# A change to a kernel

A Trainium2 kernel in raw Bass. Each change is traced through the code before it is run; then its result is given, and at the end why.

## The inputs

From the reference program:

~~~python
kernel_name = 'mk_vit_tower_cls_d4_tok_img512_r4_323f3f'
~~~

The reference program's inputs, by name, type and shape:

~~~text
x: float32 [8, 1, 128, 128]
cls_tok: float32 [1, 1, 128]
L0_tok_W1_w: float32 [128, 256]
L0_tok_W1_b: float32 [128]
L0_tok_W1_sw: float32 [128, 256]
L0_tok_W1_sb: float32 [128]
L0_tok_W2_w: float32 [128, 256]
L0_tok_W2_b: float32 [128]
L0_tok_W2_sw: float32 [128, 256]
L0_tok_W2_sb: float32 [128]
L0_tok_W3_w: float32 [128, 128]
L0_tok_W3_b: float32 [128]
L0_tok_eps_in1: float32 [256]
L0_tok_eps_out1: float32 [128]
L0_tok_eps_in2: float32 [256]
L0_tok_eps_out2: float32 [128]
L0_attn_delta_w: float32 [128, 128]
L0_attn_qkv_w: float32 [128, 128]
L0_attn_g1: float32 [16]
L0_attn_g2: float32 [16]
L0_attn_g3: float32 [16]
L0_ffn_g1: float32 [128, 8]
L0_ffn_g2: float32 [8, 128, 8]
L0_ffn_W1: float32 [8, 8, 128, 256]
L0_ffn_b1: float32 [8, 8, 256]
L0_ffn_W2: float32 [8, 8, 256, 128]
L0_ffn_b2: float32 [8, 8, 128]
L1_attn_q_w: float32 [128, 128]
L1_attn_q_b: float32 [128]
L1_attn_q_g: float32 [128]
L1_attn_q_be: float32 [128]
L1_attn_q_m: float32 [128]
L1_attn_q_v: float32 [128]
L1_attn_k_w: float32 [128, 128]
L1_attn_k_b: float32 [128]
L1_attn_k_g: float32 [128]
L1_attn_k_be: float32 [128]
L1_attn_k_m: float32 [128]
L1_attn_k_v: float32 [128]
L1_attn_v_w: float32 [128, 128]
L1_attn_v_b: float32 [128]
L1_attn_v_g: float32 [128]
L1_attn_v_be: float32 [128]
L1_attn_v_m: float32 [128]
L1_attn_v_v: float32 [128]
L1_attn_p_w: float32 [128, 128]
L1_attn_p_b: float32 [128]
L1_attn_p_g: float32 [128]
L1_attn_p_be: float32 [128]
L1_attn_p_m: float32 [128]
L1_attn_p_v: float32 [128]
L1_attn_f1_w: float32 [512, 128]
L1_attn_f1_b: float32 [512]
L1_attn_f1_g: float32 [512]
L1_attn_f1_be: float32 [512]
L1_attn_f1_m: float32 [512]
L1_attn_f1_v: float32 [512]
L1_attn_f2_w: float32 [128, 512]
L1_attn_f2_b: float32 [128]
L1_attn_f2_g: float32 [128]
L1_attn_f2_be: float32 [128]
L1_attn_f2_m: float32 [128]
L1_attn_f2_v: float32 [128]
L1_ffn_W1: float32 [8, 128, 256]
L1_ffn_b1: float32 [8, 256]
L1_ffn_W2: float32 [8, 256, 128]
L1_ffn_b2: float32 [8, 128]
L1_ffn_Wg: float32 [128, 8]
L1_ffn_bg: float32 [8]
L2_attn_W_qkv: float32 [384, 128]
L2_attn_b_qkv: float32 [384]
L2_attn_W_out: float32 [128, 128]
L2_attn_b_out: float32 [128]
L2_ffn_ln_g: float32 [128]
L2_ffn_ln_b: float32 [128]
L2_ffn_w_r: float32 [8, 128]
L2_ffn_b_r: float32 [8]
L2_ffn_W1: float32 [8, 128, 512]
L2_ffn_b1: float32 [8, 512]
L2_ffn_W2: float32 [8, 512, 128]
L2_ffn_b2: float32 [8, 128]
L3_attn_W_qkv: float32 [128, 384]
L3_attn_b_qkv: float32 [384]
L3_attn_W_out: float32 [128, 128]
L3_attn_b_out: float32 [128]
L3_attn_decay_logits: float32 [8]
L3_attn_ln_g: float32 [128]
L3_attn_ln_b: float32 [128]
L3_ffn_gate_w: float32 [16, 128]
L3_ffn_expert_bias: float32 [16]
L3_ffn_shared_gate_up: float32 [256, 128]
L3_ffn_shared_down: float32 [128, 128]
L3_ffn_expert_gate_up: float32 [16, 256, 128]
L3_ffn_expert_down: float32 [16, 128, 128]
~~~

## The kernel

This version passes the check below. Parts that the changes do not touch are left out, as marked.

~~~python
from contextlib import ExitStack
import concourse.bass as bass
import numpy as np
from concourse import mybir
F32 = mybir.dt.float32
F32R = mybir.dt.float32r
BF16 = mybir.dt.bfloat16
ALU = mybir.AluOpType
ACT = mybir.ActivationFunctionType
AX = mybir.AxisListType.X
D = 128
B = 8
# ... lines 13 to 16 left out
N = B * T
HALF = N // 2
HB = B // 2
H = 8
HD = D // H
VW = HD + 1
TT = 104
NT = N // TT
# ... lines 25 to 27 left out
CONST_BLOCKS = [
    ("ident", D), ("mean", D), ("centre", D), ("blk_mean", D), ("blk_one", D), ("blk_kv", D), ("headmask", H),
    ("rev", 16), ("index", T), ("causal", T), ("pos", NPATCH), ("perm", 7 * D), ("eps", 2),
]
CONST_AT = {}
# ... lines 33 to 41 left out
COL = {name: i for i, name in enumerate(COLS)}
# ... lines 43 to 46 left out
MAT = {name: i for i, name in enumerate(MATS)}
MATS_FIRST = MAT["a1q"]
ROUTE_W = [72, 8, 8, 16]
ROUTE_AT = [0, 72, 80, 88]
ROUTES = sum(ROUTE_W)
class Moe:
    def __init__(self, layer, experts, hidden, unroll, gated):
        self.layer, self.E, self.U, self.gated = layer, experts, unroll, gated
        self.cols = 3 * hidden if gated else 2 * hidden + hidden // D
        self.I = experts // unroll
        self.n0 = self.k0 = self.i0 = 0
# ... lines 58 to 64 stand in the diff
MOES = [Moe(0, 64, 256, 4, False), Moe(1, 8, 256, 4, False), Moe(2, 8, 512, 4, False), Moe(3, 16, 128, 4, True)]
for _m, _next in zip(MOES, MOES[1:]):
    _next.n0, _next.k0, _next.i0 = _m.n0 + _m.E, _m.k0 + _m.E * _m.S, _m.i0 + _m.I
def tower(nc, patches, consts, cols_d, mats_d, route_d, rows_eo, bias_rows,
          w_moe, b2_moe, gate_rows, out):
    ctx = ExitStack()
    with ctx:
        def sb(name, shape, dt=F32):
            return ctx.enter_context(nc.sbuf_tensor(name, shape, dt))
        def sem(name):
            return ctx.enter_context(nc.semaphore(name))
        cst = sb("cst", [D, CONST_W])
        def const(name, k=None, w=None):
            at, width = CONST_AT[name]
            if k is not None:
                at, width = at + k * w, w
            return cst[:, at:at + width]
# ... lines 82 to 86 left out
        bias_bc = sb("bias_bc", [D, 32])
        h = sb("h", [D, N])
        xn = sb("xn", [D, N])
        hx = sb("hx", [D, N])
        lnv = sb("lnv", [D, N])
        sq = sb("sq", [D, N])
        rstd = sb("rstd", [D, N])
        t = [sb(f"t{i}", [D, N]) for i in range(10)]
        qm = sb("qm", [D, H, N])
# ... lines 96 to 121 left out
        gates = sb("gates", [TT, NT, 64])
        gT = sb("gT", [64, N])
        cb = sb("cb", [D, 4, N])
        ab = sb("ab", [D, 4, HALF])
        tb = sb("tb", [D, 2, HALF])
        gb = sb("gb", [D, 4, HALF])
        vs = sb("vs", [D, 2, N])
        def eb_of(b):
            return eb[:, b % 2] if b % 4 < 2 else vs[0:T, b % 2, :].rearrange("p (h n) -> p h n", h=H)
        aff = sb("aff", [TT, NT * 16])
        rings = [sb(f"w{m.layer}_sb", [D, m.U, m.cols]) for m in (MOES[0], MOES[2])]
        w_sb = [rings[0], rings[0], rings[1], rings[1]]
        xr = sb("xr", [D, 2, N], F32R)
        wr = sb("wr", [D, 2, 2, max(m.F for m in MOES)], F32R)
        ws_sb = sb("ws_sb", [D, 384])
        b2_sb = [sb(f"b2_{m.layer}", [m.E, D]) for m in MOES[:3]]
        wr_flat = wr[:, :, :, :].rearrange("p a b n -> p (a b n)")
        perm_r = wr_flat[:, 0:7 * D]
        vr = wr_flat[:, 7 * D:7 * D + 2 * N].rearrange("p (a n) -> p a n", a=2)
        PAIR = 2 * HD
# ... lines 142 to 145 left out
        ps = ctx.enter_context(nc.psum_tensor("ps", [D, 8, BANK], F32))
        def pair(k, rows=D):
            return ps[0:rows, 2 * k:2 * k + 2, 0:HALF]
        def two(ap):
            return ap.rearrange("p (a n) -> p a n", a=2)
# ... lines 151 to 154 left out
        noise wn_ready emb_g emb_gate emb_n emb_ng emb_clamped emb_e emb_x emb_proj h_ready
        ln_centred ln_squared ln_var ln_log ln_rstd ln_out ln_post x_split pool_ready gates_stored
        a0_w a0_n a0_qa a0_max a0_inv a0_wsum a0_sq a0_ms a0_log a0_rinv a0_q a0_vF a0_vT a0_vtok a0_scores a0_ea_in a0_eb_in a0_ea a0_eb a0_eT a0_eat a0_v2
        a0_y a0_ytok a0_yT a0_yF a0_out
        bn_std bn_ready a1_qkv a1_v a1_tr a1_ktok a1_vtok a1_kv a1_kvm a1_o a1_orelu a1_p a1_prelu a1_x1
        a1_f1 a1_h1 a1_f2 a1_y
        a2_qkv a2_in a2_prod a2_io a2_rin a2_rin_i a2_rin_o a2_ri a2_rI a2_ksplit a2_vsplit a2_perm a2_prod2 a2_hats a2_sig a2_einp a2_e a2_ks a2_qk a2_A a2_vw a2_vs a2_vse a2_t a2_acc a2_r a2_out
# ... lines 162 to 179 stand in the diff
                return
            eng.wait_ge(s, value)
        block = ctx.enter_context(nc.Block())
        def mat(name):
            return mats[:, MAT[name], :]
        def c_(name):
            return col[:, COL[name]:COL[name] + 1]
        @block.sync
        def _(sp):
            sp.dma_start(col[:, :], cols_d).then_inc(S["ld_noise"], 16)
            sp.dma_start(eo_rows[:, :, :], rows_eo.rearrange("(o a) n -> o a n", o=1).broadcast_to([D, 2, D])).then_inc(S["ld_noise"], 16)
# ... lines 191 to 196 left out
            sp.dma_start(bias_bc[:, :], bias_rows.rearrange("(o n) -> o n", o=1).broadcast_to([D, 32])).then_inc(S["ld_bias"], 16)
            sp.dma_start(mats[:, MATS_FIRST:, :], mats_d[:, MATS_FIRST:, :]).then_inc(S["ld_mat1"], 16)
            for m in MOES:
                L = m.layer
                def load(i, u):
                    e = i * m.U + u + (1 if m.gated else 0)
                    if L > 0 and isinstance(i, int) and i == 0:
                        prev = MOES[L - 1]
                        sp.wait_ge(X["g_used"], prev.k0 + (prev.E - prev.U + u + 1) * prev.S)
                    if not (isinstance(i, int) and i == 0):
                        sp.wait_ge(X["g_used"], ((i - 1) * m.U + u + 1) * m.S + m.k0)
                    src = w_moe[L][e] if isinstance(e, int) else w_moe[L][bass.ds(e, 1)].rearrange("o p n -> p (o n)")
                    sp.dma_start(w_sb[L][:, u, 0:m.cols], src).then_inc(w_loaded[u], 16)
                def load_gates(i, u):
                    sp.dma_start(cb[:, u, :], gate_rows[bass.ds(i * m.U + u + m.n0, 1), :].broadcast_to([D, N])
                                 ).then_inc(gates_loaded[u], 16)
                if m.gated:
                    sp.dma_start(ws_sb[:, :], w_moe[L][0]).then_inc(S["ld_shared"], 16)
                for u in range(m.U):
                    load(0, u)
                sp.wait_ge(rt["rows"], L + 1)
                sp.dma_start(gate_rows[m.n0:m.n0 + m.E, :], gT[0:m.E, :]).then_inc(S["gates_stored"], 16)
                sp.wait_ge(S["gates_stored"], 16 * (L + 1))
# ... lines 220 to 230 left out
            sp.wait_ge(S["h_ready"], 20)
# ... lines 232 to 234 left out
        def _(pe):
            def mm(o, lhsT, rhs, start=True, stop=True, **kw):
                return nc.tensor.matmul(o, lhsT, rhs, start=start, stop=stop, **kw)
            def full(k, lhsT, src, start=True, stop=True):
                for a in range(2):
                    last = mm(ps[:, 2 * k + a, 0:HALF], lhsT, src[:, a * HALF:(a + 1) * HALF], start, stop)
                return last
            def halves(k, lhsT, src, ready):
                for a in range(2):
                    mm(ps[:, 2 * k + a, 0:HALF], lhsT, src[:, a * HALF:(a + 1) * HALF]).then_inc(ready, 1)
            def ln(k, src, ready, value):
                for a in range(2):
                    pe.wait_ge(ready, value - 1 + a)
                    mm(ps[:, a, 0:HALF], const("centre"), src[:, a * HALF:(a + 1) * HALF]).then_inc(S["ln_centred"], 1)
                for a in range(2):
                    pe.wait_ge(S["ln_squared"], 2 * k + a + 1)
                    mm(ps[:, 2 + a, 0:HALF], const("mean"), sq[:, a * HALF:(a + 1) * HALF]).then_inc(S["ln_var"], 1)
# ... lines 252 to 258 left out
            for a in range(2):
                pe.wait_ge(S["emb_x"], a + 1)
                mm(ps[:, 4 + a, 0:HP], mat("w3"), t[4][:, a * HP:(a + 1) * HP]).then_inc(S["emb_proj"], 1)
# ... lines 262 to 266 left out
            for a in range(2):
                pe.wait_ge(S["a0_sq"], a + 1)
                mm(ps[:, 2 + a, 0:HALF], const("blk_mean"), sq[:, a * HALF:(a + 1) * HALF]).then_inc(S["a0_ms"], 1)
# ... lines 270 to 276 left out
            def scores_ij(b):
                wait(pe, S["a0_ea_in"], b)
# ... lines 279 to 287 left out
            def turn(b):
                pe.wait_ge(S["a0_ea"], b + 1)
                wait(pe, S["a0_eat"], b)
                for hh in range(H):
                    last = nc.tensor.transpose(ps[0:T, 4 + hh // 4, (hh % 4) * T:(hh % 4 + 1) * T],
                                               ea[:, b % 2, hh, :], const("ident")[0:T, 0:T])
                last.then_inc(S["a0_eT"], 1)
            def weigh(b):
                pe.wait_ge(S["a0_eat"], b + 1)
                wait(pe, S["a0_ytok"], b - 1)
                for hh in range(H):
                    mm(ps[0:T, 6 + b % 2, hh * VW:(hh + 1) * VW], eat[:, b % 2, hh, :], vtok[:, b, hh, :])
                pe.wait_ge(S["a0_v2"], b + 1)
                for hh in range(H):
                    last = mm(ps[0:T, 6 + b % 2, H * VW + hh * HD:H * VW + (hh + 1) * HD],
# ... lines 303 to 305 left out
            for b in range(-2, B):
# ... lines 307 to 313 left out
                if b + 2 < B:
                    wait(pe, S["a0_eb_in"], b + 2)
# ... lines 316 to 318 left out
            def to_features(done, ready):
                for b in range(B):
                    pe.wait_ge(done, b + 1)
                    last = nc.tensor.transpose(ps[:, b // HB, (b % HB) * T:(b % HB + 1) * T], ytok[:, b, :],
                                               const("ident")[0:T, 0:T])
                last.then_inc(ready, 1)
            to_features(S["a0_ytok"], S["a0_yT"])
            pe.wait_ge(S["a0_yF"], 1)
            halves(1, mat("a0q"), t[3], S["a0_out"])
            def route(m, src, res_src):
                w, at = ROUTE_W[m.layer], ROUTE_AT[m.layer]
                for k in range(NT):
# ... lines 331 to 369 stand in the diff
                    at = 2 * D if m.gated else (m.C + c) * D
                    pe.wait_ge(X["g_ready"], k + 1)
                    mm(ps[:, 6 + a, 0:HALF], W[:, u, at:at + D], gb[:, m.slot(u, s), :], False, final and m.gated).then_inc(X["g_used"], 1)
                AHEAD = 2
                def body(i, final):
# ... lines 375 to 389 stand in the diff
                        body(i, False)
                body(m.I - 1, True)
                if not m.gated:
                    if L == 0:
                        pe.wait_ge(S["ld_bias"], 5 * 16)
                    for a in range(2):
                        mm(ps[:, 6 + a, 0:HALF], b2_sb[L][:, :], gT[0:m.E, a * HALF:(a + 1) * HALF],
                           False, True).then_inc(moe_done, 1)
            def open_sum(m, src, res_src):
                full(3, const("ident"), res_src, True, False)
                if m.gated:
                    pe.wait_ge(S["ld_shared"], 16)
                    for a in range(2):
                        for j in range(2):
                            last = mm(ps[:, 2 + 2 * a + j, 0:HALF], ws_sb[:, j * D:(j + 1) * D], src[:, a * HALF:(a + 1) * HALF])
                        last.then_inc(rt["shared_h"], 1)
            ln(1, h, S["h_ready"], 4)
            pe.wait_ge(S["ln_out"], 4)
            pe.wait_ge(S["ld_bias"], 5 * 16)
            route(MOES[0], xn, h)
            experts(MOES[0], xn)
            ln(2, h, S["h_ready"], 6)
            pe.wait_ge(S["ln_out"], 6)
            pe.wait_ge(S["ld_mat1"], 16)
            def half_mm(bank, lhsT, src, a, start=True, stop=True):
                return mm(ps[:, bank, 0:HALF], lhsT, src[:, a * HALF:(a + 1) * HALF], start, stop)
            for a in range(2):
                for k, name in enumerate(("a1q", "a1k", "a1v")):
                    half_mm(2 * k + a, mat(name), xn, a).then_inc(S["a1_qkv"], 1)
            for a in range(2):
                for k in range(2):
                    pe.wait_ge(S["a1_v"], 3 * a + 2 + k)
                    for c in range(HB):
                        last = nc.tensor.transpose(ps[0:T, 2 * k + a, c * D:(c + 1) * D],
                                                   t[1 + k][:, (a * HB + c) * T:(a * HB + c + 1) * T], const("ident"))
# ... lines 425 to 473 left out
            for j in range(2):
                for a in range(2):
                    pe.wait_ge(S["a2_prod2"], 2 * j + a + 1)
                    half_mm(4 + 2 * j + a, const("blk_one"), t[3 + j], a).then_inc(S["a2_hats"], 1)
# ... lines 478 to 483 left out
            full(1, const("blk_one"), t[3]).then_inc(S["a2_A"], 1)
            pe.wait_ge(S["a2_ksplit"], 2)
            pe.wait_ge(S["a2_perm"], 1)
            shifted(0, 1, xr).then_inc(S["a2_ks"], 1)
            pe.wait_ge(S["a2_sig"], 2)
            shifted(2, 2, xr).then_inc(S["a2_ks"], 1)
            for dlt in range(1, H):
                pe.wait_ge(S["a2_vsplit"], 2)
                wait(pe, S["a2_vse"], dlt - 1)
# ... lines 493 to 495 left out
                full(1, const("blk_one"), t[3 + dlt % 2]).then_inc(S["a2_A"], 1)
                if dlt + 2 < H:
                    shifted(2 * ((dlt + 1) % 2), dlt + 2, xr).then_inc(S["a2_ks"], 1)
# ... lines 499 to 503 left out
            pe.wait_ge(S["h_ready"], 14)
# ... lines 505 to 508 left out
            for k, name in ((1, "a3k"), (0, "a3q"), (2, "a3v")):
                full(k, mat(name), xn).then_inc(S["a3_qkv"], 1)
# ... lines 511 to 516 left out
            def scores3(b):
# ... lines 518 to 520 left out
                wait(pe, S["a3_att"], b - 1)
# ... lines 522 to 527 left out
            for b in range(B):
                if b + 1 < B:
                    scores3(b + 1)
                if b < 2:
                    pe.wait_ge(S["a3_qkc"], 1)
                    wait(pe, S["a3_den_out"], b)
                    mm(ps[:, 7, 0:HALF], const("blk_one"), t[4][:, b * HALF:(b + 1) * HALF]).then_inc(S["a3_den"], 1)
# ... lines 535 to 539 left out
                for hh in range(H):
                    rows = slice(hh // 2 * PAIR, hh // 2 * PAIR + PAIR)
# ... lines 542 to 544 left out
            for a in range(2):
                pe.wait_ge(S["a3_yF"], a + 1)
                mm(ps[:, 4 + a, 0:HALF], mat("a3o"), t[3][:, a * HALF:(a + 1) * HALF]).then_inc(S["a3_out"], 1)
# ... lines 548 to 553 left out
        def _(act):
            def fn(o, i, f, **kw):
                return nc.scalar.activation(o, i, f, **kw)
# ... lines 557 to 560 left out
            def ln(k):
# ... lines 562 to 564 left out
                for a in range(2):
                    act.wait_ge(S["ln_var"], 2 * k + a + 1)
                    fn(half(lnv, a), ps[:, 2 + a, 0:HALF], ACT.Ln, bias=eps_ln).then_inc(S["ln_log"], 1)
# ... lines 568 to 580 left out
            fn(bnst[:, 0, :], col[:, COL["bn_v_q"]:COL["bn_v_q"] + NBN], ACT.Sqrt, bias=eps_ln).then_inc(S["bn_std"], 1)
            nc.scalar.preload_act_table_set("natural_log_exp_and_others")
            for a in range(2):
                act.wait_ge(S["emb_clamped"], a + 1)
                fn(t[2][:, a * HP:(a + 1) * HP], t[0][:, a * HP:(a + 1) * HP], ACT.Exp).then_inc(S["emb_e"], 1)
                fn(t[1][:, a * HP:(a + 1) * HP], ps[:, a, 0:HP], ACT.Identity, bias=small[:, 0:1]).then_inc(S["emb_gate"], 1)
# ... lines 587 to 593 left out
            for a in range(2):
                act.wait_ge(S["a0_ms"], a + 1)
                fn(half(lnv, a), ps[:, 2 + a, 0:HALF], ACT.Ln, bias=eps_rms).then_inc(S["a0_log"], 1)
# ... lines 597 to 600 left out
            fn(decay[:, 0, :], const("index"), ACT.Exp, scale=small[:, 6:7])
            fn(decay[:, 1, :], const("index"), ACT.Exp, scale=small[:, 7:8]).then_inc(S["a3_dec"], 1)
# ... lines 603 to 608 left out
            for b in range(-1, B):
                if 0 <= b:
                    act.wait_ge(S["a0_eT"], b + 1)
                    wait(act, S["a0_y"], b - 1)
                    fn(eat[:, b % 2].rearrange("p (a h) n -> p a (h n)", a=2), pair(2, T), ACT.Copy).then_inc(S["a0_eat"], 1)
                if b + 1 < B:
                    act.wait_ge(S["a0_ea_in"], b + 2)
                    fn(ea[:, (b + 1) % 2], ea[:, (b + 1) % 2], ACT.Exp).then_inc(S["a0_ea"], 1)
                    act.wait_ge(S["a0_eb_in"], b + 2)
                    fn(eb_of(b + 1), eb_of(b + 1), ACT.Exp).then_inc(S["a0_eb"], 1)
            act.wait_ge(S["a0_yT"], 1)
# ... lines 620 to 670 stand in the diff
            ln(2)
            act.wait_ge(S["bn_ready"], 1)
            for a in range(2):
                for k in range(3):
                    act.wait_ge(S["a1_qkv"], 3 * a + k + 1)
                    bn(half(t[k], a), ps[:, 2 * k + a, 0:HALF], k).then_inc(S["a1_v"], 1)
            for a in range(2):
                act.wait_ge(S["a1_tr"], 2 * a + 2)
                fn(vtok1[:, a * HB:(a + 1) * HB, :].rearrange("p b n -> p (b n)"), ps[0:T, 2 + a, :], ACT.Copy).then_inc(S["a1_vtok"], 1)
            for a in range(2):
                act.wait_ge(S["a1_o"], a + 1)
                fn(half(t[3], a), ps[:, 6 + a, 0:HALF], ACT.Relu).then_inc(S["a1_orelu"], 1)
            for a in range(2):
                act.wait_ge(S["a1_p"], a + 1)
                bn(half(t[4], a), ps[:, a, 0:HALF], 3).then_inc(S["a1_prelu"], 1)
            for c in range(NFF1):
                for a in range(2):
                    act.wait_ge(S["a1_f1"], 2 * c + a + 1)
                    bn(half(h1[:, c, :], a), ps[:, 2 + 2 * (c % 2) + a, 0:HALF], 5 + c).then_inc(S["a1_h1"], 1)
            for a in range(2):
# ... lines 691 to 697 stand in the diff
            for a in range(2):
                for k, name in enumerate(("l2bq", "l2bk", "l2bv")):
                    act.wait_ge(S["a2_qkv"], 3 * a + k + 1)
                    fn(half(t[k], a), ps[:, 2 * k + a, 0:HALF], ACT.Identity if k == 2 else ACT.Sigmoid, bias=c_(name)).then_inc(S["a2_in"], 1)
            for a in range(2):
                act.wait_ge(S["a2_rin"], a + 1)
                fn(rin_full[0][:, a * HB:(a + 1) * HB, :].rearrange("p b (h d) -> p (b h) d", h=H),
                   rin[:, 0, a * HB:(a + 1) * HB, :].rearrange("p b h -> p (b h)").unsqueeze(2).broadcast_to([T, HB * H, HD]),
                   ACT.Copy).then_inc(S["a2_rin_i"], 1)
            for a in range(2):
                act.wait_ge(S["a2_ri"], 3 + a)
                fn(half(t[5], a), ps[:, a, 0:HALF], ACT.Copy).then_inc(S["a2_rI"], 1)
            for a in range(2):
                act.wait_ge(S["a2_hats"], a + 1)
                fn(half(t[9], a), ps[:, 4 + a, 0:HALF], ACT.Sigmoid).then_inc(S["a2_sig"], 1)
            nc.scalar.preload_act_table_set("natural_log_exp_and_others")
            for a in range(2):
                act.wait_ge(S["a2_einp"], a + 1)
                fn(half(t[6], a), half(t[6], a), ACT.Exp).then_inc(S["a2_e"], 1)
            for d in range(1, H):
                act.wait_ge(S["a2_vs"], d)
                wait(act, S["a2_t"], d - 1)
# ... lines 720 to 726 stand in the diff
            for k, name in ((1, "l3bk"), (0, "l3bq")):
                act.wait_ge(S["a3_max"], 2 - k)
                fn(two(t[k][:, :]), pair(k), ACT.Exp, bias=c_(name)).then_inc(S["a3_exp"], 1)
            act.wait_ge(S["a3_qkv"], 3)
            fn(two(t[2][:, :]), pair(2), ACT.Identity, bias=c_("l3bv")).then_inc(S["a3_v"], 1)
            act.wait_ge(S["a3_kT"], 1)
            fn(ktok[:, :, :].rearrange("p (a b) n -> p a (b n)", a=2), ps[0:T, 6:8, :], ACT.Copy).then_inc(S["a3_ktok"], 1)
            for a in range(2):
                act.wait_ge(S["a3_q"], a + 2)
                for hh in range(H // 2, H):
                    last = fn(half(qm[:, hh, :], a), half(t[0], a), ACT.Identity, scale=const("headmask")[:, hh:hh + 1])
                last.then_inc(S["a3_qa"], 1)
                if a == 0:
                    act.wait_ge(S["a3_vT"], 1)
                    act.wait_ge(S["a3_zero"], 1)
                    for c in range(2):
                        for odd in range(2):
                            last = fn(vmask[c].rearrange("p b (g o) n -> p (b g) o n", o=2)[:, :, odd, odd * HD:(odd + 1) * HD],
                                      ps[0:T, c, :].rearrange("p (g o d) -> p g o d", o=2, d=HD)[:, :, odd, :], ACT.Copy)
                    last.then_inc(S["a3_vm"], 1)
            for a in range(2):
                act.wait_ge(S["a3_out"], a + 1)
                fn(half(t[4], a), ps[:, 4 + a, 0:HALF], ACT.Identity, bias=c_("l3bo")).then_inc(S["a3_z"], 1)
# ... lines 750 to 756 stand in the diff
            V = nc.vector
            chain = [0]
            def link(ins):
                chain[0] += 1
                ins.then_inc(S["dve_chain"], 1)
                dve.wait_ge(S["dve_chain"], chain[0])
# ... lines 763 to 766 left out
            def bc(ap, *shape):
                return ap.broadcast_to(list(shape))
            def half(ap, a):
                return ap[:, a * HALF:(a + 1) * HALF]
            def per_img(cols_):
                return bc(cols_.unsqueeze(2), D, B, T)
            def pair4(k, rows=D):
                return ps[0:rows, 2 * k:2 * k + 2, 0:HALF].rearrange("p a (b t) -> p a b t", b=HB)
# ... lines 775 to 784 left out
            for l in range(2):
                row = nz[:, 0, 6 + l * D:6 + (l + 1) * D]
                tmp = t[8][:, 0:2 * D].rearrange("p (c n) -> p c n", c=2)
                link(V.tensor_tensor(tmp, mats[:, 4 + 2 * l:6 + 2 * l, :], bc(row.unsqueeze(1), D, 2, D), ALU.mult))
# ... lines 789 to 812 left out
            for a in range(2):
                dve.wait_ge(S["emb_proj"], a + 1)
                V.scalar_tensor_tensor(half(h, a).rearrange("p (b t) -> p b t", b=HB)[:, :, 1:T],
                                       ps[:, 4 + a, 0:HP].rearrange("p (b t) -> p b t", b=HB), c_("b3"),
                                       bc(const("pos").unsqueeze(1), D, HB, NPATCH), ALU.add, ALU.add).then_inc(S["h_ready"], 1)
# ... lines 818 to 856 left out
            def shift(b, pk, j, dst, done, between):
# ... lines 858 to 861 left out
                V.tensor_tensor(dst.rearrange("p (a h) n -> p a h n", a=2), pair4(pk, T),
                                bc(stat.unsqueeze(3), T, 2, HB, T), ALU.subtract).then_inc(done, 1)
# ... lines 864 to 868 left out
            def y_rows(b, eps, extra, ready, done):
                dve.wait_ge(ready, b + 1)
                rows = ps[0:T, 6 + b % 2, 0:H * VW].rearrange("p (h d) -> p h d", h=H)
# ... lines 872 to 877 left out
                link(V.reciprocal(r.unsqueeze(2), den))
                last = V.tensor_tensor(yb, rows[:, :, 0:HD], bc(r.unsqueeze(2), T, H, HD), ALU.mult)
# ... lines 880 to 883 left out
            for b in range(-2, B + 1):
                if b + 2 < B:
                    dve.wait_ge(S["a0_scores"], 2 * (b + 2) + 1)
                    wait(dve, S["a0_eT"], b + 1)
# ... lines 888 to 890 left out
                if b + 2 < B:
                    dve.wait_ge(S["a0_scores"], 2 * (b + 2) + 2)
                    wait(dve, S["a0_y"], b - 1)
# ... lines 894 to 896 left out
            for a in range(2):
                dve.wait_ge(S["a0_out"], a + 1)
                V.tensor_tensor(half(h, a), half(h, a), ps[:, 2 + a, 0:HALF], ALU.add).then_inc(S["h_ready"], 1)
            def split_high(m, i, u):
                n = i * m.U + u
                w, hi = w_sb[m.layer][:, u, 0:m.F], wr[:, u % 2, 0, 0:m.F]
                dve.wait_ge(w_loaded[u], (i + 1 + m.i0) * 16)
                if not (isinstance(n, int) and n < 2):
                    dve.wait_ge(X["h_ready"], (n - 1) * m.S + m.k0)
                V.tensor_copy(hi, w).then_inc(X["w_split_hi"], 1)
            def split_low(m, i, u):
                n = i * m.U + u
                w, hi, lo = w_sb[m.layer][:, u, 0:m.F], wr[:, u % 2, 0, 0:m.F], wr[:, u % 2, 1, 0:m.F]
                dve.wait_ge(X["w_split_hi"], n + 1 + m.n0)
                V.tensor_tensor(lo, w, hi.bitcast(F32), ALU.subtract).then_inc(X["w_split"], 1)
            def route(m):
                R, E = rt, min(m.E, 8) if m.layer == 0 else m.E
                rows = NT * (9 if m.layer == 0 else 1)
# ... lines 915 to 933 stand in the diff
                    return bc(stat.unsqueeze(2), TT, rows, E)
                top = {0: 2, 1: 1, 2: 2, 3: 3}[m.layer]
                rev = bc(revb[:, 0:E].unsqueeze(1), TT, rows, E)
                softmax = m.layer in (0, 2)
                d, e, p1, p2 = (r_s[:, k, 0:rows] for k in (3, 4, 5, 7))
                for j in range(top):
                    last_one = j + 1 == top
                    mx, rk, oh = r_s[:, j, 0:rows], r_top[:, 0:rows], r_oh[j]
                    link(V.tensor_reduce(mx, re(lg), AX, ALU.max))
                    is_top = mark(V.tensor_tensor(re(r_rank), re(lg), along(mx), ALU.is_equal))
                    if softmax and last_one:
                        V.tensor_tensor(d, mx, r_s[:, 0, 0:rows], ALU.subtract).then_inc(R["d"], 1)
                    dve.wait_ge(S["dve_chain"], is_top)
                    ranked = mark(V.tensor_tensor(re(r_rank), re(r_rank), rev, ALU.mult))
                    if m.gated and last_one:
# ... lines 949 to 951 left out
                    if softmax and last_one:
                        dve.wait_ge(R["e"], RT_E[m.layer])
# ... lines 954 to 963 left out
                    if not last_one:
                        link(V.scalar_tensor_tensor(flat, oh[:, 0:n], -1e30, flat, ALU.mult, ALU.add))
                if softmax:
                    link(V.tensor_tensor(re(r_oh[1]), re(r_oh[1]), along(p2), ALU.mult))
                    if m.layer == 2:
                        last = V.tensor_tensor(gates[:, :, 0:E], re(r_oh[0]), re(r_oh[1]), ALU.add)
                    else:
                        link(V.tensor_tensor(re(r_oh[3]), re(r_oh[0]), re(r_oh[1]), ALU.add))
                        g4 = r_oh[3][:, 0:n].rearrange("p (k r e) -> p k r e", k=NT, e=8)
                        last = V.tensor_tensor(gates[:, :, :].rearrange("p k (g e) -> p k g e", g=8), g4[:, :, 1:9, :],
                                               bc(g4[:, :, 0, :].unsqueeze(3), TT, NT, 8, 8), ALU.mult)
                elif m.layer == 1:
                    last = V.tensor_copy(gates[:, :, 0:E], re(r_oh[0]))
                else:
                    link(V.tensor_tensor(re(r_oh[0]), re(r_oh[0]), re(r_oh[2]), ALU.add))
                    link(V.tensor_tensor(re(r_oh[0]), re(r_oh[0]), re(aff), ALU.mult))
                    link(V.tensor_reduce(r_s[:, 3, 0:rows], re(r_oh[0]), AX, ALU.add))
                    link(V.tensor_scalar(r_s[:, 3, 0:rows], r_s[:, 3, 0:rows], 1e-9, None, ALU.add))
# ... lines 982 to 994 stand in the diff
                def body(i, final):
                    for u in range(m.U):
                        n = i * m.U + u
                        for s in range(m.S):
# ... lines 999 to 1006 stand in the diff
                                V.tensor_tensor(tb[:, s, :], cb_a, ps[:, 2 * s + 1, 0:HALF], ALU.mult).then_inc(X["t_ready"], 1)
                                dve.wait_ge(X["t_ready"], k - m.k0 + 1)
                            dve.wait_ge(X["a_ready"], k + 1)
                            wait(dve, X["g_used"], k - 3)
                            V.tensor_tensor(gb[:, m.slot(u, s), :], ab[:, m.slot(u, s), :], tb[:, s, :] if m.gated else cb_a,
                                            ALU.mult).then_inc(X["g_ready"], 1)
                            if not (final and u + LEAD >= m.U):
                                later = (i, u + LEAD) if u + LEAD < m.U else (i + 1, u + LEAD - m.U)
                                if s == 0:
                                    split_high(m, *later)
                                if s == 1:
                                    split_low(m, *later)
# ... lines 1019 to 1023 left out
                for a in range(2):
                    if m.gated:
                        dve.wait_ge(X["g_used"], m.k0 + m.E * m.S - 1 + a)
                    else:
                        dve.wait_ge(moe_done, 2 * L + a + 1)
                    V.tensor_copy(half(h, a), ps[:, 6 + a, 0:HALF]).then_inc(S["h_ready"], 1)
            ln(1)
            route(MOES[0])
            experts(MOES[0])
# ... lines 1033 to 1036 left out
            for a in range(2):
                dve.wait_ge(S["a1_kv"], a + 1)
                V.tensor_tensor(kv[:, a * HB:(a + 1) * HB, :], ps[:, 4 + a, :].rearrange("p (b n) -> p b n", n=D),
                                bc(const("blk_kv").unsqueeze(1), D, HB, D), ALU.mult).then_inc(S["a1_kvm"], 1)
# ... lines 1041 to 1046 left out
            for a in range(2):
                dve.wait_ge(S["a1_y"], a + 1)
                V.tensor_tensor(half(h, a), half(h, a), half(t[6], a), ALU.add).then_inc(S["h_ready"], 1)
# ... lines 1050 to 1105 left out
            for d in range(H):
                if d + 1 < H:
                    dve.wait_ge(S["a2_ks"], d + 1)
                    wait(dve, S["a2_A"], d)
                    V.tensor_tensor(two(t[3 + (d + 1) % 2][:, :]), two(q[:, :]), pair(2 * (d % 2)), ALU.mult).then_inc(S["a2_qk"], 1)
                dve.wait_ge(S["a2_A"], d + 1)
                if d == 0:
                    V.tensor_tensor(two(t[5][:, :]), two(v[:, :]), pair(1), ALU.mult).then_inc(S["a2_t"], 1)
                else:
                    dve.wait_ge(S["a2_vse"], d)
                    wait(dve, S["a2_acc"], d - 2)
                    V.tensor_tensor(two(t[7 + d % 2][:, :]), two(vs[:, d % 2, :]), pair(1), ALU.mult).then_inc(S["a2_t"], 1)
            dve.wait_ge(S["a2_acc"], H - 1)
            V.tensor_tensor(t[5][:, :], t[5][:, :], t[9][:, :], ALU.mult).then_inc(S["a2_r"], 1)
            for a in range(2):
                dve.wait_ge(S["a2_out"], a + 1)
                V.scalar_tensor_tensor(half(h, a), ps[:, 4 + a, 0:HALF], c_("l2bo"), half(h, a),
                                       ALU.add, ALU.add).then_inc(S["h_ready"], 1)
            ln(5)
            dve.wait_ge(S["ln_out"], 12)
            V.tensor_tensor(h[:, :], h[:, :], xn[:, :], ALU.add).then_inc(S["h_ready"], 2)
# ... lines 1127 to 1132 left out
            for k, name in ((1, "l3bk"), (0, "l3bq")):
                dve.wait_ge(S["a3_qkv"], {1: 1, 0: 2}[k])
                V.tensor_scalar(two(t[3 + k][:, :]), pair(k), c_(name), 0.0, ALU.add, ALU.max).then_inc(S["a3_max"], 1)
# ... lines 1136 to 1138 left out
            V.tensor_tensor(img(t[1][:, :]), img(t[1][:, :]), bc(decay[:, 1, :].unsqueeze(1), D, B, T), ALU.mult).then_inc(S["a3_q"], 1)
            dve.wait_ge(S["a3_exp"], 2)
            link(V.scalar_tensor_tensor(t[0][:, :], t[0][:, :], 1.0, t[3][:, :], ALU.min, ALU.add))
            for a in range(2):
                V.tensor_tensor(half(t[0], a).rearrange("p (b t) -> p b t", b=HB), half(t[0], a).rearrange("p (b t) -> p b t", b=HB),
                                bc(decay[:, 0, :].unsqueeze(1), D, HB, T), ALU.mult).then_inc(S["a3_q"], 1)
# ... lines 1145 to 1150 left out
            V.tensor_tensor(two(t[4][:, :]), two(t[0][:, :]), pair(3), ALU.mult).then_inc(S["a3_qkc"], 1)
            for b in range(B):
                dve.wait_ge(S["a3_scores"], b + 1)
                wait(dve, S["a3_y"], b - 1)
# ... lines 1155 to 1170 left out
            V.tensor_tensor(h[:, :], h[:, :], t[5][:, :], ALU.add).then_inc(S["h_ready"], 2)
            ln(9)
            route(MOES[3])
            experts(MOES[3])
        @block.gpsimd
        def _(pool):
# ... lines 1177 to 1183 left out
            for b in range(B):
                pool.wait_ge(S["a0_inv"], b + 1)
                wait(pool, S["a0_y"], b - 1)
                nc.gpsimd.tensor_tensor(vtok2[:, b % 2], vtok[:, b, :, 0:HD],
                                        sm[:, b % 2, 3, :].unsqueeze(2).broadcast_to([T, H, HD]), ALU.mult).then_inc(S["a0_v2"], 1)
            def split_x(m):
                pool.wait_ge(S["x_split"], 2 * m.layer + 1)
                nc.gpsimd.tensor_tensor(xr[:, 1, :], (hx if m.layer == 2 else xn)[:, :], xr[:, 0, :].bitcast(F32),
                                        ALU.subtract).then_inc(S["x_split"], 1)
            split_x(MOES[0])
            split_x(MOES[1])
            pool.wait_ge(S["ld_const"], 16)
            pool.wait_ge(moe_done, 4)
            nc.gpsimd.tensor_copy(perm_r, const("perm")).then_inc(S["a2_perm"], 1)
            pool.wait_ge(S["a2_in"], 5)
            nc.gpsimd.tensor_copy(xr[:, 0, :], t[1][:, :]).then_inc(S["a2_ksplit"], 1)
            pool.wait_ge(S["a2_ksplit"], 1)
            nc.gpsimd.tensor_tensor(xr[:, 1, :], t[1][:, :], xr[:, 0, :].bitcast(F32), ALU.subtract).then_inc(S["a2_ksplit"], 1)
            for d in range(1, H):
                pool.wait_ge(S["a2_t"], d + 1)
                wait(pool, S["a2_acc"], d - 1)
                nc.gpsimd.tensor_tensor(t[5][:, :], t[5][:, :], t[7 + d % 2][:, :], ALU.add).then_inc(S["a2_acc"], 1)
            split_x(MOES[2])
            pool.wait_ge(S["a2_t"], H)
            pool.wait_ge(moe_done, 6)
            for values in vmask:
# ... lines 1210 to 1215 stand in the diff
    def put(name, a):
        at, w = CONST_AT[name]
        c[:a.shape[0], at:at + a.shape[1]] = a
    put("ident", np.eye(D))
    put("mean", np.full((D, D), 1.0 / D))
# ... lines 1221 to 1234 left out
def kernel(**inputs):
# ... lines 1236 to 1276 left out
    route = np.concatenate([x["L0_ffn_g1"], g2, x["L1_ffn_Wg"], x["L2_ffn_w_r"].T, x["L3_ffn_gate_w"].T], axis=1)
# ... lines 1278 to 1304 left out
~~~

## The check

Each version is built for the chip and then run in the instruction-level simulator with its race detector on. The run must end, and the outputs must be finite and agree with the reference within bounds. A version can fail by a data race, a semaphore race, a deadlock, NaN or inf, wrong values, a read of memory that it has not written, or a refusal by the build. The simulator fills memory that was never written with NaN and refuses most reads of bytes that still belong to an earlier tile.

## Change 1, to the kernel above

~~~diff
--- before.py
+++ after.py
@@ -58,7 +58,7 @@
         self.C = hidden // D
         self.F = 2 * hidden if gated else hidden
         self.S = 2 * self.C
-        self.turn_bank = 0 if gated else 2
+        self.early = 2 if gated else 4
     def slot(self, u, s):
         return (u * self.S + s) % 4
 SPREAD = 2
@@ -162,18 +162,18 @@
         a3_qkv a3_v a3_lam a3_lnlam a3_dec a3_max a3_exp a3_q a3_den_out a3_inv a3_qk a3_qa a3_zero a3_vm a3_kT a3_ktok a3_kcum a3_qkc a3_den a3_vT a3_scores a3_att a3_y a3_yF a3_out a3_z
         stored""".split()
         S = {n: sem(n) for n in names}
-        rt = {n: sem(f"route_{n}") for n in ("logits", "aff", "d", "e", "gates", "turned", "rows", "shared_h", "shared_a", "shared_g")}
+        rt = {n: sem(f"route_{n}") for n in ("logits", "logits_read", "d", "e", "gates", "turned", "rows", "shared_h", "shared_a", "shared_g")}
         RT_E = {0: 1, 2: 2, 3: 2}
         moe_done = sem("moe_done")
         X = {n: sem(f"moe_{n}") for n in ("gates_spread", "gates_copied", "h_ready", "a_ready", "t_ready", "g_ready", "g_used",
                                           "w_split", "w_split_hi")}
         w_loaded = [sem(f"w_loaded{u}") for u in range(4)]
         gates_loaded = [sem(f"gates_loaded{u}") for u in range(4)]
-        def gates_there(m, i, u):
+        def gates_there(m, i, u, a):
             if u >= SPREAD:
                 return gates_loaded[u], (i + 1 + m.i0) * 16
             if isinstance(i, int) and i == 0:
-                return X["gates_copied"], SPREAD * m.layer + u + 1
+                return X["gates_copied"], 2 * (SPREAD * m.layer + u) + a + 1
             return gates_loaded[u], (i + m.i0 - m.layer) * 16
         def wait(eng, s, value):
             if isinstance(value, int) and value <= 0:
@@ -331,39 +331,49 @@
                     last = mm(ps[0:TT, 0, k * w:(k + 1) * w], src[:, k * TT:(k + 1) * TT], route_w[:, at:at + w])
                 last.then_inc(rt["logits"], 1)
                 open_sum(m, src, res_src)
-                pe.wait_ge(rt["gates"], m.layer + 1)
-                for k in range(NT):
-                    last = nc.tensor.transpose(ps[0:m.E, m.turn_bank + k // 4, (k % 4) * TT:(k % 4 + 1) * TT],
-                                               gates[:, k, 0:m.E], const("ident")[0:TT, 0:TT])
-                last.then_inc(rt["turned"], 1)
+                pe.wait_ge(S["x_split"], 2 * m.layer + 2)
+                pe.wait_ge(rt["logits_read"], m.layer + 1)
+                for s in range(m.early):
+                    if m.gated and s == 1:
+                        pe.wait_ge(rt["shared_a"], 1)
+                    first(m, 0, 0, s)
                 if m.gated:
                     for a in range(2):
                         pe.wait_ge(rt["shared_g"], a + 1)
-                        mm(ps[:, 6 + a, 0:HALF], ws_sb[:, 2 * D:3 * D], gb[:, a, :], False, False).then_inc(rt["shared_h"], 1)
+                        mm(ps[:, 6 + a, 0:HALF], ws_sb[:, 2 * D:3 * D], gb[:, 2 + a, :], False, False).then_inc(rt["shared_h"], 1)
+                pe.wait_ge(rt["gates"], m.layer + 1)
+                for k in range(NT):
+                    last = nc.tensor.transpose(ps[0:m.E, 4 + k // 4, (k % 4) * TT:(k % 4 + 1) * TT],
+                                               gates[:, k, 0:m.E], const("ident")[0:TT, 0:TT])
+                last.then_inc(rt["turned"], 1)
+            def three_pass(m, o, w, c, a):
+                for n, (wh, xh) in enumerate(((0, 0), (0, 1), (1, 0))):
+                    last = mm(o, wr[:, w, wh, c * D:(c + 1) * D], xr[:, xh, a * HALF:(a + 1) * HALF], n == 0, n == 2)
+                return last
+            def spread(m, u):
+                for a in range(2):
+                    wait(pe, X["gates_copied"], 2 * (SPREAD * m.layer + u) - 1 + a)
+                    mm(ps[:, 4 + a, 0:HALF], const("ident")[0:m.E, u:u + 1].broadcast_to([m.E, D]),
+                       gT[0:m.E, a * HALF:(a + 1) * HALF]).then_inc(X["gates_spread"], 1)
+            def first(m, i, u, s):
+                k = (i * m.U + u) * m.S + s + m.k0
+                c, a = s // 2, s % 2
+                if s == 0:
+                    pe.wait_ge(X["w_split"], i * m.U + u + 1 + m.n0)
+                    if isinstance(i, int) and i == 0 and 0 < u < SPREAD:
+                        spread(m, u)
+                if m.gated:
+                    wait(pe, X["a_ready"], k - 1)
+                    wait(pe, X["t_ready"], k - m.k0 - 1)
+                    for j in range(2):
+                        last = three_pass(m, ps[:, 2 * a + j, 0:HALF], u % 2, j, a)
+                else:
+                    wait(pe, X["a_ready"], k - 3)
+                    last = three_pass(m, ps[:, s % 4, 0:HALF], u % 2, c, a)
+                last.then_inc(X["h_ready"], 1)
             def experts(m, src):
                 L = m.layer
                 W = w_sb[L]
-                def three_pass(o, w, c, a):
-                    for n, (wh, xh) in enumerate(((0, 0), (0, 1), (1, 0))):
-                        last = mm(o, wr[:, w, wh, c * D:(c + 1) * D], xr[:, xh, a * HALF:(a + 1) * HALF], n == 0, n == 2)
-                    return last
-                def first(i, u, s):
-                    k = (i * m.U + u) * m.S + s + m.k0
-                    c, a = s // 2, s % 2
-                    if s == 0:
-                        pe.wait_ge(X["w_split"], i * m.U + u + 1 + m.n0)
-                        if isinstance(i, int) and i == 0 and u < SPREAD:
-                            wait(pe, X["gates_copied"], SPREAD * L + u)
-                            full(2, const("ident")[0:m.E, u:u + 1].broadcast_to([m.E, D]), gT[0:m.E, :]).then_inc(X["gates_spread"], 1)
-                    if m.gated:
-                        wait(pe, X["a_ready"], k - 1)
-                        wait(pe, X["t_ready"], k - m.k0 - 1)
-                        for j in range(2):
-                            last = three_pass(ps[:, 2 * a + j, 0:HALF], u % 2, j, a)
-                    else:
-                        wait(pe, X["a_ready"], k - 3)
-                        last = three_pass(ps[:, s % 4, 0:HALF], u % 2, c, a)
-                    last.then_inc(X["h_ready"], 1)
                 def second(i, u, s, final):
                     k = (i * m.U + u) * m.S + s + m.k0
                     c, a = s // 2, s % 2
@@ -375,15 +385,15 @@
                     for u in range(m.U):
                         for s in range(m.S):
                             n = u * m.S + s + AHEAD
-                            if n < m.U * m.S:
-                                first(i, n // m.S, n % m.S)
+                            if isinstance(i, int) and i == 0 and n < m.early:
+                                pass
+                            elif n < m.U * m.S:
+                                first(m, i, n // m.S, n % m.S)
                             elif not final:
-                                first(i + 1, 0, n - m.U * m.S)
+                                first(m, i + 1, 0, n - m.U * m.S)
                             second(i, u, s, final and u == m.U - 1 and s >= m.S - 2)
                 pe.wait_ge(rt["rows"], L + 1)
-                pe.wait_ge(S["x_split"], 2 * L + 2)
-                for s in range(AHEAD):
-                    first(0, 0, s)
+                spread(m, 0)
                 body(0, False)
                 if m.I > 2:
                     with pe.Fori(1, m.I - 1) as i:
@@ -620,51 +630,58 @@
             fn(two(t[3][:, :]), pair(0), ACT.Copy).then_inc(S["a0_yF"], 1)
             def x_ready(m):
                 return {0: (S["ln_out"], 4), 1: (S["ln_out"], 8), 2: (S["ln_post"], 1), 3: (S["ln_out"], 20)}[m.layer]
-            def route(m):
+            def route(m, func):
                 R = rt
                 act.wait_ge(*x_ready(m))
                 fn(xr[:, 0, :], (hx if m.layer == 2 else xn)[:, :], ACT.Copy).then_inc(S["x_split"], 1)
                 if m.gated:
                     act.wait_ge(R["logits"], m.layer + 1)
-                    fn(aff[:, :], ps[0:TT, 0, 0:NT * m.E], ACT.Sigmoid).then_inc(R["aff"], 1)
+                    fn(aff[:, :], ps[0:TT, 0, 0:NT * m.E], ACT.Sigmoid).then_inc(R["logits_read"], 1)
                     nc.scalar.preload_act_table_set("silu_and_others")
                     for a in range(2):
                         act.wait_ge(R["shared_h"], a + 1)
-                        fn(ab[:, a, :], ps[:, 2 + 2 * a, 0:HALF], ACT.Silu).then_inc(R["shared_a"], 1)
+                        fn(ab[:, 2 + a, :], ps[:, 2 + 2 * a, 0:HALF], ACT.Silu)
+                        fn(gb[:, 2 + a, :], ps[:, 3 + 2 * a, 0:HALF], ACT.Copy).then_inc(R["shared_a"], 1)
                 elif m.layer != 1:
                     act.wait_ge(R["d"], RT_E[m.layer])
                     n = NT * 9 if m.layer == 0 else NT
                     fn(r_s[:, 4, 0:n], r_s[:, 3, 0:n], ACT.Exp).then_inc(R["e"], 1)
                     if m.layer == 2:
                         nc.scalar.preload_act_table_set("gelu_and_others")
+                for k in range(2):
+                    activate(m, 0, 0, k, func)
                 act.wait_ge(R["turned"], m.layer + 1)
-                fn(gT[0:m.E, 0:4 * TT], ps[0:m.E, m.turn_bank, 0:4 * TT], ACT.Copy)
-                fn(gT[0:m.E, 4 * TT:N], ps[0:m.E, m.turn_bank + 1, 0:N - 4 * TT], ACT.Copy).then_inc(R["rows"], 1)
+                fn(gT[0:m.E, 0:4 * TT], ps[0:m.E, 4, 0:4 * TT], ACT.Copy)
+                fn(gT[0:m.E, 4 * TT:N], ps[0:m.E, 5, 0:N - 4 * TT], ACT.Copy).then_inc(R["rows"], 1)
+                for k in range(2, m.early):
+                    activate(m, 0, 0, k, func)
+            def activate(m, i, u, s, func):
+                k = (i * m.U + u) * m.S + s + m.k0
+                act.wait_ge(X["h_ready"], k + 1)
+                wait(act, X["g_ready"], k - 3)
+                if m.gated:
+                    fn(ab[:, m.slot(u, s), :], ps[:, 2 * s, 0:HALF], func).then_inc(X["a_ready"], 1)
+                else:
+                    at = 2 * m.C * D + s // 2
+                    bias = w_sb[m.layer][:, u, at:at + 1]
+                    fn(ab[:, s % 4, :], ps[:, s % 4, 0:HALF], func, bias=bias).then_inc(X["a_ready"], 1)
             def experts(m, func):
                 L = m.layer
                 def body(i):
                     for u in range(m.U):
-                        n = i * m.U + u
                         if isinstance(i, int) and i == 0 and u < SPREAD:
-                            act.wait_ge(X["gates_spread"], SPREAD * L + u + 1)
-                            fn(two(cb[:, u, :]), pair(2), ACT.Copy).then_inc(X["gates_copied"], 1)
-                        for s in range(m.S):
-                            k = n * m.S + s + m.k0
-                            act.wait_ge(X["h_ready"], k + 1)
-                            wait(act, X["g_ready"], k - 3)
-                            if m.gated:
-                                fn(ab[:, m.slot(u, s), :], ps[:, 2 * s, 0:HALF], func).then_inc(X["a_ready"], 1)
-                            else:
-                                at = 2 * m.C * D + s // 2
-                                bias = w_sb[L][:, u, at:at + 1]
-                                fn(ab[:, s % 4, :], ps[:, s % 4, 0:HALF], func, bias=bias).then_inc(X["a_ready"], 1)
+                            for a in range(2):
+                                act.wait_ge(X["gates_spread"], 2 * (SPREAD * L + u) + a + 1)
+                                fn(cb[:, u, a * HALF:(a + 1) * HALF], ps[:, 4 + a, 0:HALF], ACT.Copy).then_inc(X["gates_copied"], 1)
+                        for s in range(m.early if isinstance(i, int) and i + u == 0 else 0, m.S):
+                            activate(m, i, u, s, func)
                 body(0)
                 if m.I > 2:
                     with act.Fori(1, m.I - 1) as i:
                         body(i)
                 body(m.I - 1)
             ln(1)
-            route(MOES[0])
+            route(MOES[0], ACT.Relu)
             experts(MOES[0], ACT.Relu)
             def bn(o, i, k):
                 return fn(o, i, ACT.Relu, scale=bns[:, k:k + 1], bias=bnb[:, k:k + 1])
@@ -691,7 +708,7 @@
                 act.wait_ge(S["a1_f2"], a + 1)
                 bn(half(t[6], a), ps[:, 6 + a, 0:HALF], 4).then_inc(S["a1_y"], 1)
             ln(3)
-            route(MOES[1])
+            route(MOES[1], ACT.Relu)
             experts(MOES[1], ACT.Relu)
             ln(4)
             nc.scalar.preload_act_table_set("sigmoid_and_others")
@@ -720,7 +737,7 @@
                 fn(two(vs[:, d % 2, :]), pair(3), ACT.Copy).then_inc(S["a2_vse"], 1)
             ln(5)
             ln(6)
-            route(MOES[2])
+            route(MOES[2], ACT.Gelu)
             experts(MOES[2], ACT.Gelu)
             nc.scalar.preload_act_table_set("natural_log_exp_and_others")
             ln(7)
@@ -750,7 +767,7 @@
             ln(8)
             ln(9)
             nc.scalar.preload_act_table_set("sigmoid_and_others")
-            route(MOES[3])
+            route(MOES[3], ACT.Silu)
             experts(MOES[3], ACT.Silu)
         @block.vector
         def _(dve):
@@ -915,19 +932,27 @@
                 n = rows * E
                 flat = lg[:, 0:n]
                 logits = ps[0:TT, 0, 0:n]
+                for u in range(2 if m.gated else 1):
+                    split_high(m, 0, u)
+                    split_low(m, 0, u)
                 if m.gated:
-                    dve.wait_ge(R["aff"], 1)
+                    dve.wait_ge(R["logits_read"], m.layer + 1)
                     logits = aff[:, :]
                 else:
                     dve.wait_ge(R["logits"], m.layer + 1)
                 if m.layer == 0:
-                    link(V.tensor_copy(flat, logits))
+                    last = V.tensor_copy(flat, logits)
                 else:
                     if m.layer == 1:
                         dve.wait_ge(S["ld_bias"], 5 * 16)
                     at = {1: 0, 2: 8, 3: 16}[m.layer]
-                    link(V.tensor_tensor(flat.rearrange("p (r e) -> p r e", e=E), logits.rearrange("p (r e) -> p r e", e=E),
-                                         bc(bias_bc[0:TT, at:at + E].unsqueeze(1), TT, rows, E), ALU.add))
+                    last = V.tensor_tensor(flat.rearrange("p (r e) -> p r e", e=E), logits.rearrange("p (r e) -> p r e", e=E),
+                                           bc(bias_bc[0:TT, at:at + E].unsqueeze(1), TT, rows, E), ALU.add)
+                if m.gated:
+                    link(last)
+                else:
+                    last.then_inc(R["logits_read"], 1)
+                    dve.wait_ge(R["logits_read"], m.layer + 1)
                 def re(ap):
                     return ap[:, 0:n].rearrange("p (r e) -> p r e", e=E)
                 def along(stat):
@@ -982,13 +1007,6 @@
                     link(V.reciprocal(r_s[:, 4, 0:rows], r_s[:, 3, 0:rows]))
                     last = V.tensor_tensor(gates[:, :, 0:E], re(r_oh[0]), along(r_s[:, 4, 0:rows]), ALU.mult)
                 last.then_inc(R["gates"], 1)
-                if m.gated:
-                    for a in range(2):
-                        dve.wait_ge(R["shared_a"], a + 1)
-                        V.tensor_tensor(gb[:, a, :], ab[:, a, :], ps[:, 3 + 2 * a, 0:HALF], ALU.mult).then_inc(R["shared_g"], 1)
-                for u in range(2 if m.gated else 1):
-                    split_high(m, 0, u)
-                    split_low(m, 0, u)
             def experts(m):
                 L = m.layer
                 LEAD = 2 if m.gated else 1
@@ -999,8 +1017,8 @@
                             k = n * m.S + s + m.k0
                             a = s % 2
                             cb_a = cb[:, u, a * HALF:(a + 1) * HALF]
-                            if s == 0:
-                                dve.wait_ge(*gates_there(m, i, u))
+                            if s == 0 or s == 1 and isinstance(i, int) and i == 0 and u < SPREAD:
+                                dve.wait_ge(*gates_there(m, i, u, a))
                             if m.gated:
                                 dve.wait_ge(X["h_ready"], k + 1)
                                 wait(dve, X["g_ready"], k - 1)
@@ -1210,6 +1228,9 @@
                 last = nc.gpsimd.memset(values, 0.0)
             last.then_inc(S["a3_zero"], 1)
             split_x(MOES[3])
+            for a in range(2):
+                pool.wait_ge(rt["shared_a"], a + 1)
+                nc.gpsimd.tensor_tensor(gb[:, 2 + a, :], gb[:, 2 + a, :], ab[:, 2 + a, :], ALU.mult).then_inc(rt["shared_g"], 1)
 def constants():
     blk = np.kron(np.eye(H), np.ones((HD, HD)))
     c = np.zeros((D, CONST_W), np.float32)
~~~

### Trace

1. The hunks, in order.
- `Moe`: `turn_bank` goes and `early` comes (2 gated, 4 otherwise).
- Semaphores: `logits_read` added; `gates_there` takes `a`, with `gates_copied` counted per half.
- PE `route`: the first products of expert 0 go to banks 0-3 before `gates`; shared rhs becomes `gb[:, 2 + a]`; transposes go to banks 4,5. `three_pass`, `spread`, `first` are lifted out of `experts`.
- PE `experts`: skips products below `early`; `spread(m, 0)` after `rows`; the `x_split` wait moves to `route`.
- ACT: `aff` signals `logits_read`; shared path writes `ab` and `gb` slots 2,3; `activate` lifted, partly run in `route`; `cb` copied by halves; `func` passed at four calls.
- DVE: splits move ahead of the logits; logits read signals `logits_read`; shared product removed; a second gate wait at s == 1.
- Pool: the shared product on `gb`, `ab` slots 2,3.

2. Constants. S is 4, 4, 8, 2; k0 is 0, 256, 288, 352; n0 is 0, 64, 72, 80; I is 16, 2, 2, 4. Every k0 is a multiple of 4, so slot k%4 carries across layers.

3. Names. `route` on PE calls `first`, defined later in the same function, but the first call `route(MOES[0], xn, h)` comes after all definitions. The same holds for `activate` on ACT. `split_high` stands before DVE `route`. Nothing is unbound.

4. Is bank 0 overwritten while logits are read? `first(m, 0, 0, 0)` writes bank 0 behind `pe.wait_ge(rt["logits_read"], m.layer + 1)`. Layers 0,1,2 get 1,2,3 from DVE's read of `ps[0:TT, 0, 0:n]`; layer 3 gets 4 from ACT's sigmoid. Two engines increment this semaphore, but layer 3's sigmoid follows `ln_out` 20, which follows DVE's layer 2 work, so each value has one source. DVE itself waits for the same value before using `lg`, replacing `link`; gated keeps `link(last)` and the chain count stays right.

5. Banks 1-3. Layer norms use 0-3, and PE waits for `ln_out` before route in the printed layer 0 case. For the others, `x_split >= 2L+2` follows ACT's `act.wait_ge(*x_ready(m))`, hence the normalised result. Nongated products s=0..3 take banks 0..3, with `wait(pe, X["a_ready"], k - 3)` asking at most k0, already met.

6. Early split. DVE writes `wr[:, 0]` (and slot 1 when gated) before the logits wait. Can a previous reader be live? DVE ended the previous experts on `moe_done`, which follows every product in PE order. `perm_r` and `vr` share `wr`; Pool writes `perm_r` after `moe_done` 4, past layer 1. The last attention-2 outputs that DVE consumed, `a2_out`, follow the shifted matmuls in PE order, so layer 2's split is safe. The weights: `load(0, u)` on SP comes before its `rows` wait and depends only on the prior layer's `g_used`, so the earlier `w_loaded` wait cannot close a cycle.

7. Layer 0 by hand. DVE: split gives `w_split` 1; logits read gives `logits_read` 1. PE: after `x_split` 2, four products, `h_ready` 1..4, then waits `gates` 1. ACT: Exp after `d`, activate k=0,1, wait `turned` 1, copy banks 4,5 to `gT`, `rows` 1, activate k=2,3. DVE needs only `e` from ACT, available before the activates. PE's products s=2,3 need no activate. No cycle.
Then PE: `spread(m, 0)` waits -1 and 0, so none; `rows` has ordered ACT's reads of banks 4,5. ACT copies halves, `gates_copied` 1, 2. Body: n=2 and 3 skipped, `second` k=0,1; then n=4 calls `first(m, 0, 1, 0)`: `w_split` 2 comes from DVE at u=0, s=1 after product 1, and that needs `gates_copied` 2 and `a_ready` 2 only. `spread(m, 1)` waits 1 then 2, each the copy of the very bank it overwrites.

8. Counts for later layers. Entering L, `gates_copied` and `gates_spread` are 4L. `spread(m, 0)` waits 4L-1, 4L; ACT waits `gates_spread` 4L+2u+a+1; DVE waits `gates_copied` the same value. For a looped trip i=5, `gates_there` falls to `gates_loaded`, and the skip test is false since i is not an int. The last trip is int 15, also not 0.

9. Layer 2, S=8. Products 0..3 early; ACT does 0,1 and then 2,3 in route, and `range(4, 8)` in experts. PE at u=0, s=2 issues n=4, waiting `a_ready` 289, met by k=288. Each product is issued and activated once. Bank 0 at n=4 is free. Gelu is preloaded before the activates, after the Exp.

10. Layer 3 shared path. `open_sum` fills banks 2,3 and 4,5. PE: s=0 writes banks 0,1; then `shared_a` 1, which ACT posts after reading 2 and 3; then s=1 writes 2,3. ACT's shared reads both come before its activates and need only `shared_h` 2 from `open_sum`, so no cycle. The Silu carries no increment, but the following Copy does; the Trainium skill's PSUM page says ScalarE's queue is strict FIFO, so the Copy's completion covers it for Pool's read of `ab[:, 2 + a]`.
Banks 4,5 before the transposes: PE waits `shared_g` 2, Pool waits `shared_a` 2, so ACT's reads are over.

11. Is Pool's operand legal? `gb` and `ab` are SBUF; the PSUM value was first copied by ACT. The output equals its first input exactly, in place, on the same partitions. Pool reaches this after `split_x(MOES[3])`, whose `x_split` PE also needs first. No circularity.

12. Slots 2,3 reuse. ACT's k=354 writes `ab[:, 2]`; `g_ready >= 351` is already met and does not protect. What does: `turned` 4 follows PE's `shared_g` waits, and ACT passed `turned` before experts. DVE's k=354 writes `gb[:, 2]`; `g_used >= 351` is no guard either, but DVE waits `h_ready` 355, raised by a matmul after the shared one, and matmuls complete in program order per the Trainium skill's TensorE page. The early activates touch slots 0,1 only.

13. u=0, s=0: n=2 is not below 2, so `first(m, 0, 1, 0)`: `w_split` 82 from the two route splits, `spread(m, 1)` after `gates_copied` 13 then 14, `a_ready` 353, `t_ready` 1 from DVE's first `tb`, which needs only `h_ready` and the first copied half. DVE's split of expert 2 waits `h_ready` 354, both early products. It moves on.

14. Accumulation. Banks 6,7 open with start in `open_sum`; nothing moved into them, and the transposes sit in 4,5. The left-out alias definitions and SP lines cannot be judged.

15. Weighing: no unmet wait, double issue or unordered bank reuse was found. The riskiest access is ACT and DVE taking `ab`/`gb` slots 2,3 after Pool's product, closed by PE's `pe.wait_ge(rt["shared_g"], a + 1)` before `turned`. The forecast is a pass, with residual risk in unseen aliases.

Verdict before the run: it passes the check (chance of passing: 85 in 100).

### Result

The version passed the check.

## Why change 1 passed

A near version failed with a data race:

~~~text
PsumBankConflict: PSUM bank conflict (core 0): Activation READ(ps) and the earlier PE WRITE(ps) both use PSUM bank 2, partitions 0-31, and nothing orders them: the earlier instruction is PE instruction #2112 and engine Activation is only synchronized with PE instructions through #2101.
Prior Instruction I-2248 :  PE Matmult out=[dt.float32@ps_set+1024:[[4096, 128], [1, 260]]] in=[dt.float32r@xr_set+260:[[1040, 128], [1, 260]], dt.float32r@wr_set+512:[[2048, 128], [1, 128]]] start_tensor_calc=False stop_tensor_calc=True tile_size=(128, 128) tile_position=(0, 0) 
[cut]
~~~

From that version to this one:

~~~diff
--- before.py
+++ after.py
@@ -335,4 +335,6 @@
                 pe.wait_ge(rt["logits_read"], m.layer + 1)
                 for s in range(m.early):
+                    if m.gated and s == 1:
+                        pe.wait_ge(rt["shared_a"], 1)
                     first(m, 0, 0, s)
                 if m.gated:
~~~

The easiest place to break is layer 3's early product s == 1. `open_sum` leaves the shared expert's halves in banks 2,3 and 4,5, and ACT reads banks 2 and 3 for a=0. `first(m, 0, 0, 1)` then writes `ps[:, 2 * a + j, 0:HALF]` with a=1, which is banks 2 and 3 again.

Its other waits do not cover those reads. `logits_read` 4 is posted by the sigmoid, before the Silu and the Copy. `a_ready` 352 is already met, and the `t_ready` value is 0, so that wait is skipped. The line that orders the pair is `pe.wait_ge(rt["shared_a"], 1)`. ACT posts `shared_a` 1 on the Copy out of bank 3, after the Silu out of bank 2. Product s == 0 takes banks 0 and 1, so it needs no such wait.

The near version lacks exactly that wait. Its message names an Activation read and a PE write in bank 2. The write starts at `ps_set+1024` (bank 2, at 512 floats a bank) and reads `xr_set+260` (half a=1) with `wr_set+512` (the low weights). That is the third pass of s == 1, j == 0. The reader is likely the a=0 Silu, as the message prints no operand for it. The rule comes from the message. The Trainium skill's PSUM page likewise makes two engines on one bank and quadrant a collision.

The trace in hindsight. The forecast was right. Step 10 decided it: it puts `shared_a` 1, posted "after reading 2 and 3", ahead of the write to those banks, and the near run shows that this wait is needed.

Step 7 is false in "needs `gates_copied` 2 and `a_ready` 2 only": `w_split` 2 also needs `w_loaded[1]` at 16 and `w_split_hi` 2. SP supplies the load independently, so no cycle follows.

Step 10 also takes "strict FIFO" to mean that the Copy's completion covers the Silu's write; the page states queue order, so for the chip that inference stays open. Step 6's account of `a2_out` and `vr`, and step 14's aliases, rested partly on left-out lines. The pass settles these for the simulator only.

To carry over. When a matmul is moved ahead of the point where another engine has emptied its PSUM banks, list the banks of each early product and find, for each, a wait on an increment posted after the last read of that bank; a semaphore posted by an earlier read on the same engine is not enough.
